# A change to a kernel

A Trainium2 kernel in raw Bass. Each change is traced through the code before it is run; then its result is given, and at the end why.

## The inputs

From the reference program:

~~~python
kernel_name = 'mk_flamingo_gated_d1_seqx_r8_66e871'
~~~

The reference program's inputs, by name, type and shape:

~~~text
x: float32 [8, 256, 128]
ctx_1024: float32 [8, 64, 128]
g_xattn: float32 [1]
g_ffn: float32 [1]
L0_xattn_Wq: float32 [128, 128]
L0_xattn_bq: float32 [128]
L0_xattn_Wk: float32 [128, 128]
L0_xattn_bk: float32 [128]
L0_xattn_Wv: float32 [128, 128]
L0_xattn_bv: float32 [128]
L0_xattn_Wo: float32 [128, 128]
L0_xattn_bo: float32 [128]
L0_ffn_w_router: float32 [128, 8]
L0_ffn_w1: float32 [8, 128, 512]
L0_ffn_b1: float32 [8, 512]
L0_ffn_w2: float32 [8, 512, 128]
L0_ffn_b2: float32 [8, 128]
~~~

## The kernel

This version passes the check below. Parts that the changes do not touch are left out, as marked.

~~~python
import concourse.bass as bass
import numpy as np
from concourse import mybir
from contextlib import ExitStack
F32 = mybir.dt.float32
BF16 = mybir.dt.bfloat16
I32 = mybir.dt.int32
U32 = mybir.dt.uint32
ALU = mybir.AluOpType
ACT = mybir.ActivationFunctionType
AX = mybir.AxisListType
P = 128
B, S, D = 8, 256, 128
N = 64
HEADS = 16
HD = D // HEADS
TOPK = 32
E_N = 8
F = 512
FC = F // P
TILES = B * S // P
PAIRS = HEADS // 2
VW = 2 * HD + 2
SCALE = float(HD) ** -0.5
NEG = -3.0e38
DROP = -float(2 ** 100)
HN = N // 2
HALF = TOPK // 2
DROPPED = P * HEADS * (N - TOPK)
EPS = 1e-5
# ... lines 31 to 37 stand in the diff
C_UPTO = C_EDGE + CT
C_UNIT = C_UPTO + E_N * E_N
C_BEFORE = C_UNIT + UNITS
C_W = C_BEFORE + P
LOOPS = ((4, 8), (10, 14))
FIRST_UNITS = 10
def build(nc, t):
    ctx = ExitStack()
    with ctx:
        def sb(name, shape, dt=F32):
            return ctx.enter_context(nc.sbuf_tensor(name, shape, dt))
        def ps(name, shape):
            return ctx.enter_context(nc.psum_tensor(name, shape, F32))
        def sem(name):
            return ctx.enter_context(nc.semaphore(name))
        x_all = sb("x_all", [P, TILES, D])
        const = sb("const", [P, C_W])
        ident = const[:, C_ID:C_ID + P]
# ... lines 56 to 60 left out
        ones_row = sb("ones_row", [1, P])
        ones_col = sb("ones_col", [P, 1])
# ... lines 63 to 66 left out
        wo = sb("wo", [P, D])
# ... lines 68 to 71 left out
        bv_row = sb("bv_row", [1, D])
        bo_row = sb("bo_row", [1, D])
        gates = sb("gates", [P, 2])
        tg = sb("tg", [P, 2])
        k_t = sb("k_t", [P, B, N])
        kb = sb("kb", [P, B, HEADS, N])
# ... lines 78 to 81 left out
        xn = sb("xn", [P, 2, D])
        xn_t = sb("xn_t", [P, 2, P])
# ... lines 84 to 90 stand in the diff
        limit = sb("limit", [P, HEADS])
        row_max = sb("row_max", [P, 2, HEADS])
        z_sb = sb("z_sb", [P, 2, PAIRS, P])
        drop = sb("drop", [P, 2, HEADS, N], BF16)
        count = sb("count", [P, 1])
        count_all = sb("count_all", [1, 1], I32)
        work = sb("work", [P, HEADS, N])
        work8 = sb("work8", [P, HEADS, 8])
        drop_id = sb("drop_id", [P, P], BF16)
        p_t = sb("p_t", [P, PAIRS, P])
        rden = sb("rden", [P, HEADS])
        cn = sb("cn", [P, D])
        c_t = sb("c_t", [P, P])
# ... lines 104 to 117 left out
        share_all = sb("share_all", [P, TILES])
        chosen = sb("chosen", [P, TILES, E_N], BF16)
        before = sb("before", [P, P], BF16)
        ones_bf = sb("ones_bf", [P, P], BF16)
        full = sb("full", [P, E_N, CT])
        n_units = sb("n_units", [P, E_N])
        upto = sb("upto", [P, E_N, E_N])
        last_unit = sb("last_unit", [P, E_N])
        first_unit = sb("first_unit", [P, E_N])
        place = sb("place", [P, CT, E_N])
        place_own = sb("place_own", [P, CT, E_N])
        slot_f = sb("slot_f", [P, CT])
        slot = sb("slot", [P, CHUNKS, CT], U32)
        past = sb("past", [1, UNITS, E_N])
# ... lines 132 to 144 stand in the diff
        ps_y01 = [ps(f"ps_y{i}", [P, 512]) for i in range(2)]
        ps_y = [b[:, 0:D] for b in ps_y01]
        ps_rank = ps_y01[0][:, D:D + CT * E_N].rearrange("p (t e) -> p t e", e=E_N)
        ps_total = ps_y01[0][:, D + CT * E_N:D + (CT + 1) * E_N]
        ps_front = ps("ps_front", [P, 512])
        ps_xt, ps_q, ps_xs = ps_front[:, 0:128], ps_front[:, 128:256], ps_front[:, 256:384]
        ps_att = ps("ps_att", [P, 512])
        ps_pv = ps_att[:, 0:PAIRS * VW].rearrange("p (j v) -> p j v", v=VW)
        ps_c = ps_x2 = ps_att[:, 144:272]
        ps_o = ps_att[:, 272:400]
        ps_l = ps_att[:, 400:408]
        ps_count = ps_att[0:1, 408:409]
        x_first, x_rest = sem("x_first"), sem("x_rest")
        w_q, w_kv, w_late, w_moe, consts_in = sem("w_q"), sem("w_kv"), sem("w_late"), sem("w_moe"), sem("consts_in")
        consts_set, gate_ready = sem("consts_set"), sem("gate_ready")
        k_mm, k_ready, kb_zero, kb_ready = sem("k_mm"), sem("k_ready"), sem("kb_zero"), sem("kb_ready")
        v_mm, vb_zero, v_ready = sem("v_mm"), sem("vb_zero"), sem("v_ready")
        st1_raw, st1, var1, rsq1, r1 = sem("st1_raw"), sem("st1"), sem("var1"), sem("rsq1"), sem("r1")
        xn_ready, xt_mm, xt_ready, q_mm, q_ready = sem("xn_ready"), sem("xt_mm"), sem("xt_ready"), sem("q_mm"), sem("q_ready")
        s_mm, s_ready = sem("s_mm"), sem("s_ready")
        paired, max_ready, negated = sem("paired"), sem("max_ready"), sem("negated")
        found, removed = sem("found"), sem("removed")
        crossed, limit_ready, drop_ready, z_ready = sem("crossed"), sem("limit_ready"), sem("drop_ready"), sem("z_ready")
        count_mm, count_read, drop_ok = sem("count_mm"), sem("count_read"), sem("drop_ok")
        drop_id_set, p_mm, pt_ready = sem("drop_id_set"), sem("p_mm"), sem("pt_ready")
        pv_mm, rden_ready, cn_ready, c_mm, ct_ready, o_mm = sem("pv_mm"), sem("rden_ready"), sem("cn_ready"), sem("c_mm"), sem("ct_ready"), sem("o_mm")
        x1_ready = sem("x1_ready")
        st2_raw, st2, var2, rsq2, r2 = sem("st2_raw"), sem("st2"), sem("var2"), sem("rsq2"), sem("r2")
        xn2_kept = sem("xn2_kept")
        xn2_ready, x2_mm, x2_ready, l_mm = sem("xn2_ready"), sem("x2_mm"), sem("x2_ready"), sem("l_mm")
        top_ready, dl_ready, el_ready, idx_ready = sem("top_ready"), sem("dl_ready"), sem("el_ready"), sem("idx_ready")
        share_a, idxf_ready, share_ready, chosen_ready = sem("share_a"), sem("idxf_ready"), sem("share_ready"), sem("chosen_ready")
# ... lines 177 to 233 stand in the diff
            return k is None or k - lag >= n
        @block.sync
        def _(sp):
            sp.dma_start(x_all[:, 0:2, :], t["x"][:, 0:2, :]).then_inc(x_first, 16)
            sp.dma_start(const[:], t["const"]).then_inc(consts_in, 16)
            sp.dma_start(wq[:], t["wq"]).then_inc(w_q, 16)
            sp.dma_start(bq[:], t["bq"]).then_inc(w_q, 16)
            sp.dma_start(x_all[:, 2:TILES, :], t["x"][:, 2:TILES, :]).then_inc(x_rest, 16)
            sp.wait_ge(zeros_set, 1)
# ... lines 243 to 282 stand in the diff
            nc.gpsimd.memset(ones_row[:], 1.0).then_inc(consts_set, 1)
            nc.gpsimd.memset(half_neg[:], -0.5).then_inc(consts_set, 1)
            nc.gpsimd.memset(ones_col[:], 1.0).then_inc(consts_set, 1)
# ... lines 286 to 301 left out
                nc.gpsimd.tensor_scalar(r_[:, 1:2], mv_[:, 0:1], r_[:, 0:1], -1.0, ALU.mult, ALU.mult).then_inc(r_sem, 1)
            def spread_keys(b):
# ... lines 304 to 314 stand in the diff
            def gather(ch):
                pool.wait_ge(y_out, 16 * UNITS * (ch + 1))
# ... lines 317 to 323 stand in the diff
                    spread_keys(0)
                if has(kk, 0):
                    pool.wait_ge(max_ready, k + 1)
                    if later(kk, 0, 2):
                        pool.wait_ge(p_mm, k - 1)
                    nc.gpsimd.tensor_tensor(z_sb[:, par].rearrange("p j (h n) -> p (j h) n", h=2), s_sb[:, par],
                                            row_max[:, par].unsqueeze(2).to_broadcast([P, HEADS, N]),
                                            ALU.subtract).then_inc(z_ready, 1)
                if has(kk, 2):
# ... lines 333 to 338 stand in the diff
                    for b in range(1, B):
                        spread_keys(b)
# ... lines 341 to 349 stand in the diff
        def _(act):
            act.dma_start(wk[:], t["wk"]).then_inc(w_kv, 16)
# ... lines 352 to 355 left out
            act.dma_start(gates[:], t["gates"]).then_inc(w_late, 16)
            act.dma_start(wo[:], t["wo"]).then_inc(w_late, 16)
            act.dma_start(bo_row[:], t["bo"]).then_inc(w_late, 16)
            act.dma_start(wr[:], t["wr"]).then_inc(w_late, 16)
            for free_two in (xs_ready, h_ready, y_ready):
                act.sem_inc(free_two, 2)
            def norm(xin, r_, out, r_sem, n, out_sem):
                act.wait_ge(r_sem, n + 1)
                nc.scalar.activation(out, xin, ACT.Identity, scale=r_[:, 0:1], bias=r_[:, 1:2]).then_inc(out_sem, 1)
# ... lines 365 to 409 stand in the diff
                if att:
                    act.wait_ge(p_mm, k)
                    if later(kk, 1, 1):
# ... lines 413 to 419 stand in the diff
                    act.wait_ge(c_mm, k)
# ... lines 421 to 438 stand in the diff
                    nc.scalar.activation(xn_t[:, par, :], ps_xt, ACT.Copy).then_inc(xt_ready, 1)
                    if kk == -2:
# ... lines 441 to 446 stand in the diff
                    for hh in range(2):
                        rows = slice(64 * hh, 64 * hh + 64)
                        src = ps_p[rows, :, :].rearrange("p b (j h d) -> p b j h d", h=2, d=HD)[:, :, :, hh, :]
                        nc.scalar.activation(vb[rows, :, :, hh * HD:hh * HD + HD], src, ACT.Copy).then_inc(v_ready, 1)
                    act.wait_ge(w_late, 64)
# ... lines 452 to 454 left out
            nc.scalar.activation(k_t[:], ps_s[:, 0:8, :], ACT.Identity, bias=bk[:]).then_inc(k_ready, 1)
            run(step, -2, TILES + 2)(act)
            act.wait_ge(y_out, 16 * UNITS)
# ... lines 458 to 473 stand in the diff
                nc.vector.tensor_copy(work[:], s_sb[:, par])
                with dve.Fori(0, TOPK // 8):
                    dve.drain()
                    for h in range(HEADS):
                        nc.vector.max(work8[:, h, :], work[:, h, :])
                    dve.drain()
                    for h in range(HEADS):
                        nc.vector.match_replace(work[:, h, :], work8[:, h, :], work[:, h, :], NEG)
                dve.drain()
                nc.vector.tensor_scalar(drop[:, par], work[:], NEG, None, ALU.is_gt)
                dve.drain()
            def check_ties(k, par, kk):
                if not has(kk, 1):
                    return
                nxt = (par + 1) % 2
                dve.wait_ge(count_read, k)
# ... lines 490 to 493 left out
                dve.sem_inc(drop_ok, 1)
            def dispatch(ch):
                p0 = 10 * ch + 1
                dve.wait_ge(rank_mm, ch + 1)
                nc.vector.tensor_tensor(full[:], ps_total.unsqueeze(2).to_broadcast([P, E_N, CT]),
                                        edges.unsqueeze(1).to_broadcast([P, E_N, CT]), ALU.is_gt).then_inc(plan, 1)
                dve.wait_ge(plan, p0)
                nc.vector.tensor_reduce(n_units[:], full[:], AX.X, ALU.add).then_inc(plan, 1)
                dve.wait_ge(plan, p0 + 1)
                nc.vector.tensor_tensor(upto[:], n_units[:].unsqueeze(1).to_broadcast([P, E_N, E_N]),
                                        upto_mask.rearrange("p (a b) -> p a b", b=E_N), ALU.mult).then_inc(plan, 1)
                dve.wait_ge(plan, p0 + 2)
                nc.vector.tensor_reduce(last_unit[:], upto[:], AX.X, ALU.add).then_inc(plan, 1)
                dve.wait_ge(plan, p0 + 3)
                nc.vector.tensor_tensor(first_unit[:], last_unit[:], n_units[:], ALU.subtract).then_inc(plan, 1)
                dve.wait_ge(plan, p0 + 4)
                nc.vector.scalar_tensor_tensor(place[:], first_unit[:].unsqueeze(1).to_broadcast([P, CT, E_N]), float(P),
                                               ps_rank, ALU.mult, ALU.add).then_inc(plan, 1)
                dve.wait_ge(plan, p0 + 5)
                nc.vector.tensor_tensor(place_own[:], place[:], chosen[:, ch * CT:ch * CT + CT, :], ALU.mult).then_inc(plan, 1)
                dve.wait_ge(plan, p0 + 6)
                nc.vector.tensor_reduce(slot_f[:], place_own[:], AX.X, ALU.add).then_inc(plan, 1)
                nc.vector.tensor_tensor(past[:], last_unit[0:1, :].unsqueeze(1).to_broadcast([1, UNITS, E_N]),
                                        unit_no[0:1, :].unsqueeze(2).to_broadcast([1, UNITS, E_N]), ALU.is_le).then_inc(plan, 1)
                dve.wait_ge(plan, p0 + 7)
                nc.vector.tensor_copy(slot[:, ch, :], slot_f[:]).then_inc(slot_ready, 1)
                dve.wait_ge(plan, p0 + 8)
                nc.vector.tensor_reduce(expert_f[:], past[:], AX.X, ALU.add).then_inc(plan, 1)
                dve.wait_ge(plan, p0 + 9)
                nc.vector.tensor_scalar(expert[:, ch, :], expert_f[:], float(E_N - 1), None, ALU.min).then_inc(expert_ready, 1)
# ... lines 524 to 550 stand in the diff
                    dve.nop(nofuse=True)
                    nc.vector.max(top8[:], ps_l).then_inc(top_ready, 1)
                    dve.wait_ge(top_ready, k - 1)
                    nc.vector.tensor_scalar(dl[:], top8[:], top8[:, 0:1], None, ALU.subtract).then_inc(dl_ready, 1)
                    nc.vector.max_index(idx8[:], top8[:], ps_l).then_inc(idx_ready, 1)
# ... lines 556 to 562 stand in the diff
                    dve.wait_ge(el_ready, k - 1)
                    nc.vector.reciprocal(share[:], esum[:]).then_inc(share_a, 1)
                    dve.wait_ge(idxf_ready, k - 1)
                    nc.vector.tensor_scalar(chosen[:, bass.ds(k - 2, 1), :].rearrange("p a e -> p (a e)"), iota8, idxf[:],
                                            None, ALU.is_equal).then_inc(chosen_ready, 1)
# ... lines 568 to 576 stand in the diff
                    if kk == 0:
                        dve.wait_ge(x_rest, 16)
                    if later(kk, -2, 2):
                        dve.wait_ge(r1, k + 1)
                    nc.vector.bn_stats(stats[:, par, :], x_all[:, bass.ds(k + 2, 1), :].rearrange("p a d -> p (a d)")
                                       ).then_inc(st1_raw, 1)
                    dve.wait_ge(st1_raw, k + 3)
                    dve.nop(nofuse=True)
                    nc.vector.bn_aggr(mv[:, par, :], stats[:, par, :]).then_inc(st1, 1)
# ... lines 586 to 592 stand in the diff
                    nc.vector.reciprocal(rden[:].rearrange("p (j h) -> p j h", h=2), den).then_inc(rden_ready, 1)
                    dve.wait_ge(rden_ready, k)
                    nc.vector.tensor_tensor(cn[:].rearrange("p (j h d) -> p j h d", h=2, d=HD),
# ... lines 596 to 612 stand in the diff
                        dve.wait_ge(gate_ready, 1)
                    x1 = x1_all[:, bass.ds(k - 1, 1), :].rearrange("p a d -> p (a d)")
                    nc.vector.scalar_tensor_tensor(x1, ps_o, tg[:, 0:1],
                                                   x_all[:, bass.ds(k - 1, 1), :].rearrange("p a d -> p (a d)"),
                                                   ALU.mult, ALU.add).then_inc(x1_ready, 1)
                if sel:
                    dve.wait_ge(limit_ready, k + 1)
                    if later(kk, 0, 2):
                        dve.wait_ge(p_mm, k - 1)
                    if later(kk, 0, 1):
                        dve.wait_ge(count_mm, k)
                    nc.vector.scalar_tensor_tensor(drop[:, par], s_sb[:, par], 0.0,
                                                   limit[:].unsqueeze(2).to_broadcast([P, HEADS, N]),
                                                   ALU.add, ALU.is_le, accum_out=count[:]).then_inc(drop_ready, 1)
# ... lines 627 to 637 left out
            nc.vector.tensor_scalar(drop_id[:], ident, DROP, None, ALU.mult).then_inc(drop_id_set, 1)
            nc.vector.tensor_copy(before[:], const[:, C_BEFORE:C_BEFORE + P]).then_inc(before_set, 1)
            run(step, -2, TILES + 2)(dve)
            dve.wait_ge(chosen_ready, TILES)
            dispatch(1)
            dve.wait_ge(share_ready, TILES)
# ... lines 644 to 646 left out
        def _(pe):
            def unit_rows(u, fronts):
                pe.wait_ge(xs_in[u.slot], u.uses * 16)
                pe.wait_ge(xs_ready, u.n + 2)
                pe.wait_ge(q_ready, fronts)
                nc.tensor.transpose(ps_xs, xs_ring[:, u.slot, :], ident).then_inc(xs_mm, 1)
            def unit_hidden(u):
                pe.wait_ge(w_in[u.slot], u.uses * 16)
# ... lines 655 to 674 stand in the diff
                    left = CT - 1 - tt
                    nc.tensor.matmul(ps_rank[:, tt + 1:CT, :], ones_bf[:],
                                     own[:, tt:tt + 1, :].to_broadcast([P, left, E_N]), start=False, stop=(left == 1))
                for tt in range(CT):
                    last = nc.tensor.matmul(ps_total, ones_bf[:], own[:, tt, :], start=(tt == 0), stop=(tt == CT - 1))
                last.then_inc(rank_mm, 1)
            def step(k, par, kk, half, units):
                nxt = (par + 1) % 2
                att, rou = has(kk, 1), has(kk, 2)
# ... lines 684 to 692 stand in the diff
                    unit_rows(u[0], fronts)
                if rou:
                    pe.wait_ge(xn2_ready, k - 1)
                    pe.wait_ge(count_read, k if kk is None or kk <= TILES else TILES)
                    nc.tensor.transpose(ps_x2, xn2[:, par, :], ident).then_inc(x2_mm, 1)
                    pe.wait_ge(x2_ready, k - 1)
# ... lines 699 to 706 stand in the diff
                    if kk == 1:
                        pe.wait_ge(drop_id_set, 1)
                    pe.wait_ge(s_ready, (k + 1) if kk is None or kk < TILES else TILES)
                    for j in range(PAIRS):
                        nc.tensor.matmul(ps_p[:, j, :], z_sb[:, nxt, j, :], ident, start=True, stop=False, is_transpose=True)
# ... lines 712 to 719 stand in the diff
                        pe.wait_ge(idx_ready, k - 1)
                    for j in range(PAIRS):
                        last = nc.tensor.matmul(ps_pv[:, j, :], p_t[:, j, :],
# ... lines 723 to 740 stand in the diff
                    if kk == -1:
                        pe.wait_ge(v_ready, 2)
                    if not att and later(kk, -1, 1):
                        pe.wait_ge(s_ready, k + 1)
                    for hh in range(2):
                        last = nc.tensor.matmul(ps_s[:, 8 * hh:8 * hh + 8, :], q_t[:, nxt, :],
# ... lines 747 to 758 stand in the diff
                        pe.wait_ge(q_ready, k + 2)
                    if units:
                        pe.wait_ge(xs_ready, units[-1].n + 3)
                    nc.tensor.transpose(ps_xt, xn[:, par, :], ident).then_inc(xt_mm, 1)
                    pe.wait_ge(xt_ready, k + 3)
# ... lines 764 to 769 stand in the diff
            nc.tensor.matmul(ps_s[:, 0:8, :], wk[:], ctx_t[:, :, 0, :], start=True, stop=True).then_inc(k_mm, 1)
            pe.wait_ge(consts_set, 4)
            pe.wait_ge(k_ready, 1)
            for b in range(B):
                nc.tensor.matmul(ps_p[:, b, :], ctx_t[:, b, :, :].rearrange("p a n -> p (a n)"), wv[:], start=True, stop=False)
                last = nc.tensor.matmul(ps_p[:, b, :], ones_row[:], bv_row[:], start=False, stop=True)
            last.then_inc(v_mm, 1)
            pe.wait_ge(consts_in, 16)
            run(step, -2, TILES + 2)(pe)
            rank(1)
            pe.wait_ge(expert_ready, 2)
            second_chunk(pe, lambda u: unit_rows(u, TILES), unit_hidden, unit_out)
# ... lines 782 to 825 left out
~~~

## The check

Each version is built for the chip and then run in the instruction-level simulator with its race detector on. The run must end, and the outputs must be finite and agree with the reference within bounds. A version can fail by a data race, a semaphore race, a deadlock, NaN or inf, wrong values, a read of memory that it has not written, or a refusal by the build. The simulator fills memory that was never written with NaN and refuses most reads of bytes that still belong to an earlier tile. The race detector takes semaphore waits and drains, with what follows from them, as order. Queue order serves between TensorE's matmuls and transposes, except in the row-tile case below; on another engine it does not order a compute instruction's write after an earlier compute instruction's read, whatever the distance. It also counts as data races, when nothing orders them, two engines on one PSUM bank and 32-partition quadrant, reads included; two matmuls from different row tiles of one tiling mode into one bank and quadrant; and two Pool instructions in which different Q7 cores both read or both write the same 16 partitions, the cores being counted from each operand's start partition. A wait on an engine's compute instruction covers its earlier compute instructions. Most reads of SBUF or PSUM bytes last written under another tensor's name are refused, padding included.

## Change 1, to the kernel above

~~~diff
--- before.py
+++ after.py
@@ -31,7 +31,8 @@
 CHUNKS = 2
 CT = TILES // CHUNKS
 UNITS = CT + E_N - 1
-RING = 4
+RINGS = (4, 5)
+PLACES = ((0, 1, 2, 3), (4, 5, 6, 7, 8))
 WW = 2 * F + FC + D
 C_ID, C_HM, C_IOTA = 0, 128, 144
 C_EDGE = C_IOTA + E_N
@@ -84,7 +85,7 @@
         q_t = sb("q_t", [P, 2, P])
         s_sb = sb("s_sb", [P, 2, HEADS, N])
         hi = sb("hi", [P, HEADS, HN])
-        pairs = sb("pairs", [P, 2 * HEADS, HN])
+        pairs = sb("pairs", [P, 2, 2 * HEADS, HN])
         rest = sb("rest", [P, 2 * HEADS, HN])
         ranks = sb("ranks", [P, 2 * HEADS, HALF])
         cross = sb("cross", [P, HEADS, HALF])
@@ -132,13 +133,12 @@
         expert_f = sb("expert_f", [1, UNITS])
         expert = sb("expert", [1, CHUNKS, UNITS], I32)
         zeros = sb("zeros", [P, D])
-        w_ring = sb("w_ring", [P, RING, WW])
-        xs_ring = sb("xs_ring", [P, RING, D])
+        w_ring = sb("w_ring", [P, sum(RINGS), WW])
+        xs_ring = sb("xs_ring", [P, sum(RINGS), D])
         xs_t = sb("xs_t", [P, 2, P])
         h_t = sb("h_t", [P, 2, FC, P])
         y_all = sb("y_all", [P, UNITS, D])
         y_back = sb("y_back", [P, CHUNKS, CT, D])
-        o_sb = sb("o_sb", [P, CHUNKS, CT, D])
         ps_s = ps("ps_s", [P, HEADS, N])
         ps_p = ps_s[:].rearrange("p (j h) n -> p j (h n)", h=2)
         ps_h = [ps(f"ps_h{i}", [P, FC, P]) for i in range(2)]
@@ -177,57 +177,50 @@
         rank_mm, plan = sem("rank_mm"), sem("plan")
         slot_ready, expert_ready, scattered, cleared = sem("slot_ready"), sem("expert_ready"), sem("scattered"), sem("cleared")
         zeros_set, before_set = sem("zeros_set"), sem("before_set")
-        w_in = [sem(f"w_in{i}") for i in range(RING)]
-        xs_in = [sem(f"xs_in{i}") for i in range(RING)]
+        w_in = [sem(f"w_in{i}") for i in range(sum(RINGS))]
+        xs_in = [sem(f"xs_in{i}") for i in range(sum(RINGS))]
         xs_mm, xs_ready, h_mm, h_ready, y_mm, y_ready = (sem("xs_mm"), sem("xs_ready"), sem("h_mm"), sem("h_ready"),
                                                         sem("y_mm"), sem("y_ready"))
         y_out, out_ready, stored = sem("y_out"), sem("out_ready"), sem("stored")
-        y_in = [sem(f"y_in{ch}") for ch in range(CHUNKS)]
+        y_in = [[sem(f"y_in{ch}_{tt}") for tt in range(CT)] for ch in range(CHUNKS)]
         block = ctx.enter_context(nc.Block())
         class Unit:
-            def __init__(self, chunk, j, slot, turn):
-                self.chunk, self.j, self.slot = chunk, j, slot
-                self.n = j + chunk * UNITS
-                self.uses = turn + 1 + chunk * len(range(slot, UNITS, RING))
+            def __init__(self, chunk, turn, r, even=0):
+                self.chunk, self.slot, self.uses = chunk, PLACES[chunk][r], turn + 1
+                self.j = turn * RINGS[chunk] + r
+                self.n = self.j + chunk * UNITS
+                self.par = even if type(turn) is not int else self.n % 2
+        def unit(chunk, j):
+            return Unit(chunk, j // RINGS[chunk], j % RINGS[chunk])
         def run(step_of, first, last):
             def go(eng):
                 def peeled(k):
                     j = 2 * (k - FIRST_UNITS)
-                    js = range(j, UNITS if k == TILES else j + 2) if FIRST_UNITS <= k <= TILES else ()
-                    step_of(k, k % 2, k, k // 2, [Unit(0, j, j % RING, j // RING) for j in js])
+                    js = range(j, UNITS if k == TILES + 1 else j + 2) if FIRST_UNITS <= k else ()
+                    step_of(k, k % 2, k, k // 2, [unit(0, j) for j in js])
                 k = first
                 for a, b in LOOPS:
                     for k in range(k, min(a, last)):
                         peeled(k)
                     with eng.Fori(a // 2, b // 2) as i:
                         for par in range(2):
-                            slots = range(2 * par, 2 * par + 2) if a >= FIRST_UNITS else ()
+                            cs = range(2 * (par - FIRST_UNITS), 2 * (par - FIRST_UNITS) + 2) if a >= FIRST_UNITS else ()
                             step_of(i * 2 + par, par, None, i,
-                                    [Unit(0, i * 4 - 2 * FIRST_UNITS + u, u, i - FIRST_UNITS // 2) for u in slots])
+                                    [Unit(0, i + c // RINGS[0], c % RINGS[0], c % 2) for c in cs])
                     k = b
                 for k in range(k, last):
                     peeled(k)
             return go
         def second_chunk(eng, rows, hidden, out):
-            def unit(j):
-                return Unit(1, j, j % RING, j // RING)
-            rows(unit(0))
-            rows(unit(1))
-            hidden(unit(0))
-            turns = (UNITS - 2) // RING
-            with eng.Fori(0, turns) as i:
-                def in_turn(j):
-                    return Unit(1, i * RING + j, j % RING, i + j // RING)
-                for j in range(RING):
-                    rows(in_turn(j + 2))
-                    hidden(in_turn(j + 1))
-                    out(in_turn(j))
-            for j in range(turns * RING, UNITS):
+            rows(unit(1, 0))
+            rows(unit(1, 1))
+            hidden(unit(1, 0))
+            for j in range(UNITS):
                 if j + 2 < UNITS:
-                    rows(unit(j + 2))
+                    rows(unit(1, j + 2))
                 if j + 1 < UNITS:
-                    hidden(unit(j + 1))
-                out(unit(j))
+                    hidden(unit(1, j + 1))
+                out(unit(1, j))
         def has(k, lag):
             return k is None or 0 <= k - lag < TILES
         def later(k, lag, n):
@@ -243,40 +236,46 @@
             for ch in range(CHUNKS):
                 sp.dma_start(t["xs"][ch].rearrange("(j p) d -> p j d", p=P),
                              zeros[:].unsqueeze(1).to_broadcast([P, UNITS, D])).then_inc(cleared, 16)
-            def load(u):
-                e = sp.value_load(expert[0:1, u.chunk, bass.ds(u.j, 1)], min_val=0, max_val=E_N - 1)
+            def unit_expert(u):
+                return sp.value_load(expert[0:1, u.chunk, bass.ds(u.j, 1)], min_val=0, max_val=E_N - 1)
+            def load_weights(u, e):
                 sp.dma_start(w_ring[:, u.slot, :], t["w"][bass.ds(e, 1), :, :].rearrange("a p n -> (a p) n")
                              ).then_inc(w_in[u.slot], 16)
+            def load_rows(u):
                 sp.dma_start(xs_ring[:, u.slot, :], t["xs"][u.chunk][bass.ds(u.j * P, P), :]).then_inc(xs_in[u.slot], 16)
-            def store_then_load(u, more):
+            def first_loads(ch):
+                sp.wait_ge(expert_ready, ch + 1)
+                for r in range(RINGS[ch]):
+                    load_weights(unit(ch, r), unit_expert(unit(ch, r)))
+                sp.wait_ge(scattered, 16 * CT * (ch + 1))
+                for r in range(RINGS[ch]):
+                    load_rows(unit(ch, r))
+            def store_then_load(u, ahead):
+                if ahead:
+                    e = unit_expert(ahead)
                 sp.wait_ge(y_ready, u.n + 3)
                 sp.dma_start(t["ys"][u.chunk][bass.ds(u.j * P, P), :],
                              y_all[:, bass.ds(u.j, 1), :].rearrange("p a d -> p (a d)")).then_inc(y_out, 16)
-                if more:
-                    load(Unit(u.chunk, u.j + RING, u.slot, 0))
-            def first_loads(ch):
-                sp.wait_ge(expert_ready, ch + 1)
-                sp.wait_ge(scattered, 16 * CT * (ch + 1))
-                for j in range(RING):
-                    load(Unit(ch, j, j, 0))
+                if ahead:
+                    load_weights(ahead, e)
+                    load_rows(ahead)
+            def stores_and_loads(ch):
+                ring = RINGS[ch]
+                turns = (UNITS - ring) // ring
+                with sp.Fori(0, turns) as i:
+                    for r in range(ring):
+                        store_then_load(Unit(ch, i, r), Unit(ch, i + 1, r))
+                for j in range(turns * ring, UNITS):
+                    store_then_load(unit(ch, j), unit(ch, j + ring) if j + ring < UNITS else None)
             first_loads(0)
-            with sp.Fori(LOOPS[1][0] // 2, LOOPS[1][1] // 2) as i:
-                for u in range(RING):
-                    store_then_load(Unit(0, i * RING - 2 * FIRST_UNITS + u, u, 0), True)
-            for j in range(2 * (LOOPS[1][1] - FIRST_UNITS), UNITS):
-                store_then_load(Unit(0, j, j % RING, 0), j + RING < UNITS)
+            stores_and_loads(0)
             first_loads(1)
-            turns = (UNITS - RING) // RING
-            with sp.Fori(0, turns) as i:
-                for u in range(RING):
-                    store_then_load(Unit(1, i * RING + u, u, 0), True)
-            for j in range(turns * RING, UNITS):
-                store_then_load(Unit(1, j, j % RING, 0), j + RING < UNITS)
+            stores_and_loads(1)
             for ch in range(CHUNKS):
-                for tt in range(CT):
-                    sp.wait_ge(out_ready, ch * CT + tt + 1)
-                    sp.dma_start(t["out"][:, ch * CT + tt, :], o_sb[:, ch, tt, :]).then_inc(stored, 16)
-            sp.wait_ge(stored, 16 * TILES)
+                for tt in range(0, CT, 2):
+                    sp.wait_ge(out_ready, ch * CT + tt + 2)
+                    sp.dma_start(t["out"][:, ch * CT + tt:ch * CT + tt + 2, :], y_back[:, ch, tt:tt + 2, :]).then_inc(stored, 16)
+            sp.wait_ge(stored, 16 * TILES // 2)
         @block.gpsimd
         def _(pool):
             nc.gpsimd.memset(zeros[:], 0.0).then_inc(zeros_set, 1)
@@ -304,11 +303,11 @@
                 nc.gpsimd.tensor_tensor(kb[:, b, :, :], k_t[:, b, :].unsqueeze(1).to_broadcast([P, HEADS, N]),
                                         head_mask.unsqueeze(2).to_broadcast([P, HEADS, N]),
                                         ALU.mult).then_inc(kb_ready, 1)
-            def scatter(ch):
+            def scatter(ch, tiles):
                 pool.wait_ge(cleared, 16 * CHUNKS)
                 pool.wait_ge(slot_ready, ch + 1)
                 pool.wait_ge(xn2_kept, CT * (ch + 1))
-                for tt in range(CT):
+                for tt in tiles:
                     nc.gpsimd.indirect_dma_start(
                         t["xs"][ch], bass.IndirectOffsetOnAxis(slot[:, ch, tt:tt + 1], 0),
                         xn2_all[:, ch * CT + tt, :], None).then_inc(scattered, 16)
@@ -317,7 +316,7 @@
                 for tt in range(CT):
                     nc.gpsimd.indirect_dma_start(
                         y_back[:, ch, tt, :], None, t["ys"][ch],
-                        bass.IndirectOffsetOnAxis(slot[:, ch, tt:tt + 1], 0)).then_inc(y_in[ch], 16)
+                        bass.IndirectOffsetOnAxis(slot[:, ch, tt:tt + 1], 0)).then_inc(y_in[ch][tt], 16)
             def step(k, par, kk, half, units):
                 if kk == -2:
                     pool.wait_ge(k_ready, 1)
@@ -333,6 +332,8 @@
                     pool.wait_ge(xn2_ready, k - 1)
                     nc.gpsimd.tensor_copy(xn2_all[:, bass.ds(k - 2, 1), :].rearrange("p a d -> p (a d)"), xn2[:, par, :]
                                           ).then_inc(xn2_kept, 1)
+                if kk == CT + 1:
+                    scatter(0, range(CT // 2))
                 if has(kk, -2):
                     rsqrt(st1, var1, rsq1, r1, mv[:, par, :], rstd[:, par, :], k + 2)
                 if kk == -2:
@@ -341,9 +342,9 @@
                 if has(kk, 1):
                     rsqrt(st2, var2, rsq2, r2, mv2[:], rstd2[:], k - 1)
                 if kk == CT + 1:
-                    scatter(0)
+                    scatter(0, range(CT // 2, CT))
             run(step, -2, TILES + 2)(pool)
-            scatter(1)
+            scatter(1, range(CT))
             gather(0)
             gather(1)
         @block.scalar
@@ -365,45 +366,33 @@
             def unit_rows(u):
                 act.wait_ge(xs_mm, u.n + 1)
                 act.wait_ge(h_mm, u.n + 1)
-                nc.scalar.activation(xs_t[:, u.slot % 2, :], ps_xs, ACT.Copy).then_inc(xs_ready, 1)
+                nc.scalar.activation(xs_t[:, u.par, :], ps_xs, ACT.Copy).then_inc(xs_ready, 1)
             def unit_hidden(u):
                 act.wait_ge(h_mm, u.n + 3)
                 act.wait_ge(y_mm, u.n + 1)
                 for c in range(FC):
-                    last = nc.scalar.activation(h_t[:, u.slot % 2, c, :], ps_h[u.slot % 2][:, c, :], ACT.Relu,
+                    last = nc.scalar.activation(h_t[:, u.par, c, :], ps_h[u.par][:, c, :], ACT.Relu,
                                                 bias=w_ring[:, u.slot, 2 * F + c:2 * F + c + 1])
                 last.then_inc(h_ready, 1)
             def unit_out(u):
                 act.wait_ge(y_mm, u.n + 3)
-                nc.scalar.activation(y_all[:, bass.ds(u.j, 1), :].rearrange("p a d -> p (a d)"), ps_y[u.slot % 2], ACT.Copy
+                nc.scalar.activation(y_all[:, bass.ds(u.j, 1), :].rearrange("p a d -> p (a d)"), ps_y[u.par], ACT.Copy
                                      ).then_inc(y_ready, 1)
             def step(k, par, kk, half, units):
                 nxt = (par + 1) % 2
                 sel, att, rou = has(kk, 0), has(kk, 1), has(kk, 2)
                 u = units + [None] * (3 - len(units))
-                if att:
-                    act.wait_ge(count_mm, k)
-                    if later(kk, 1, 1):
-                        act.wait_ge(drop_ok, k - 1)
-                    nc.scalar.activation(count_all[:], ps_count, ACT.Copy).then_inc(count_read, 1)
                 if u[0]:
                     unit_rows(u[0])
                 if rou:
                     if later(kk, 2, 1):
                         act.wait_ge(xn2_kept, k - 2)
                     norm(x1_all[:, bass.ds(k - 2, 1), :], rstd2, xn2[:, par, :], r2, k - 2, xn2_ready)
-                if sel:
-                    act.wait_ge(paired, 2 * k + 1)
-                    if later(kk, 0, 1):
-                        act.wait_ge(found, 4 * k)
-                    nc.scalar.activation(pairs[:, HEADS:2 * HEADS, :], hi[:], ACT.Copy, scale=-1.0).then_inc(negated, 1)
                 if rou:
                     act.wait_ge(x2_mm, k - 1)
                     nc.scalar.activation(xn2_t[:], ps_x2, ACT.Copy).then_inc(x2_ready, 1)
                 if u[0]:
                     unit_hidden(u[0])
-                if u[1]:
-                    unit_rows(u[1])
                 if rou:
                     act.wait_ge(dl_ready, k - 1)
                     nc.scalar.activation(el[:], dl[:], ACT.Exp, accum_out=esum[:]).then_inc(el_ready, 1)
@@ -413,7 +402,13 @@
                         act.wait_ge(pv_mm, k - 1)
                     nc.scalar.activation(p_t[:], ps_p, ACT.Exp, scale=SCALE).then_inc(pt_ready, 1)
                 if u[1]:
-                    unit_hidden(u[1])
+                    unit_rows(u[1])
+                if has(kk, -1):
+                    act.wait_ge(s_mm, k + 2)
+                    if later(kk, -1, 2):
+                        act.wait_ge(z_ready, k)
+                        act.wait_ge(drop_ok, k)
+                    nc.scalar.activation(s_sb[:, nxt], ps_s[:], ACT.Copy).then_inc(s_ready, 1)
                 if u[0]:
                     unit_out(u[0])
                 if att:
@@ -421,18 +416,6 @@
                     if later(kk, 1, 1):
                         act.wait_ge(o_mm, k - 1)
                     nc.scalar.activation(c_t[:], ps_c, ACT.Copy).then_inc(ct_ready, 1)
-                if has(kk, -1):
-                    act.wait_ge(s_mm, k + 2)
-                    if later(kk, -1, 2):
-                        act.wait_ge(z_ready, k)
-                        act.wait_ge(drop_ok, k)
-                    nc.scalar.activation(s_sb[:, nxt], ps_s[:], ACT.Copy).then_inc(s_ready, 1)
-                if u[1]:
-                    unit_out(u[1])
-                if u[2]:
-                    unit_rows(u[2])
-                    unit_hidden(u[2])
-                    unit_out(u[2])
                 if has(kk, -2):
                     norm(x_all[:, bass.ds(k + 2, 1), :], rstd[:, par, :], xn[:, par, :], r1, k + 2, xn_ready)
                     act.wait_ge(xt_mm, k + 3)
@@ -441,6 +424,24 @@
                         act.wait_ge(w_q, 32)
                     act.wait_ge(q_mm, k + 3)
                     nc.scalar.activation(q_t[:, par, :], ps_q, ACT.Identity, bias=bq[:]).then_inc(q_ready, 1)
+                if has(kk, -1):
+                    act.wait_ge(paired, 2 * k + 3)
+                    if later(kk, -1, 2):
+                        act.wait_ge(removed, 2 * k)
+                    nc.scalar.activation(pairs[:, nxt, HEADS:2 * HEADS, :], hi[:], ACT.Copy, scale=-1.0).then_inc(negated, 1)
+                if u[1]:
+                    unit_hidden(u[1])
+                if sel:
+                    act.wait_ge(count_mm, k + 1)
+                    if later(kk, 0, 1):
+                        act.wait_ge(drop_ok, k)
+                    nc.scalar.activation(count_all[:], ps_count, ACT.Copy).then_inc(count_read, 1)
+                if u[1]:
+                    unit_out(u[1])
+                if u[2]:
+                    unit_rows(u[2])
+                    unit_hidden(u[2])
+                    unit_out(u[2])
                 if kk == -2:
                     act.wait_ge(v_mm, 1)
                     act.wait_ge(vb_zero, 3)
@@ -458,16 +459,16 @@
             second_chunk(act, unit_rows, unit_hidden, unit_out)
         @block.vector
         def _(dve):
-            def find(k, r, side):
-                src = rest if r else pairs
+            def find(k, par, r, side):
+                src = rest[:] if r else pairs[:, par]
                 for g in range(side * HEADS, side * HEADS + HEADS):
                     last = nc.vector.max(ranks[:, g, 8 * r:8 * r + 8], src[:, g, :])
                 last.then_inc(found, 1)
-            def remove(k, side):
+            def remove(k, par, side):
                 dve.wait_ge(found, 4 * k + 1 + side)
                 dve.nop(nofuse=True)
                 for g in range(side * HEADS, side * HEADS + HEADS):
-                    last = nc.vector.match_replace(rest[:, g, :], ranks[:, g, 0:8], pairs[:, g, :], NEG)
+                    last = nc.vector.match_replace(rest[:, g, :], ranks[:, g, 0:8], pairs[:, par, g, :], NEG)
                 last.then_inc(removed, 1)
             def drop_exactly(par):
                 dve.drain()
@@ -524,27 +525,16 @@
             def combine(ch):
                 for tt in range(CT):
                     tile = ch * CT + tt
-                    if tt == 0:
-                        dve.wait_ge(y_in[ch], 16 * CT)
-                    nc.vector.scalar_tensor_tensor(o_sb[:, ch, tt, :], y_back[:, ch, tt, :], share_all[:, tile:tile + 1],
+                    dve.wait_ge(y_in[ch][tt], 16)
+                    nc.vector.scalar_tensor_tensor(y_back[:, ch, tt, :], y_back[:, ch, tt, :], share_all[:, tile:tile + 1],
                                                    x1_all[:, tile, :], ALU.mult, ALU.add).then_inc(out_ready, 1)
             def step(k, par, kk, half, units):
                 nxt = (par + 1) % 2
                 sel, att, rou, fr = has(kk, 0), has(kk, 1), has(kk, 2), has(kk, -2)
                 if sel:
-                    dve.wait_ge(s_ready, k + 1)
-                    if later(kk, 0, 1):
-                        dve.wait_ge(negated, k)
-                    nc.vector.tensor_tensor(hi[:], s_sb[:, par, :, 0:HN], s_sb[:, par, :, HN:N], ALU.max).then_inc(paired, 1)
-                    nc.vector.tensor_tensor(pairs[:, 0:HEADS, :], s_sb[:, par, :, 0:HN], s_sb[:, par, :, HN:N], ALU.min
-                                            ).then_inc(paired, 1)
-                    dve.wait_ge(paired, 2 * k + 1)
-                    if later(kk, 0, 2):
-                        dve.wait_ge(z_ready, k - 1)
-                    nc.vector.tensor_reduce(row_max[:, par], hi[:], AX.X, ALU.max).then_inc(max_ready, 1)
                     dve.wait_ge(paired, 2 * k + 2)
                     dve.nop(nofuse=True)
-                    find(k, 0, 0)
+                    find(k, par, 0, 0)
                 check_ties(k, par, kk)
                 if rou:
                     dve.wait_ge(l_mm, k - 1)
@@ -556,7 +546,7 @@
                 if sel:
                     dve.wait_ge(negated, k + 1)
                     dve.nop(nofuse=True)
-                    find(k, 0, 1)
+                    find(k, par, 0, 1)
                 if rou:
                     dve.wait_ge(idx_ready, k - 1)
                     nc.vector.tensor_copy(idxf[:], idx8[:, 0:1]).then_inc(idxf_ready, 1)
@@ -568,9 +558,11 @@
                     dve.wait_ge(share_a, k - 1)
                     nc.vector.tensor_scalar(share_all[:, bass.ds(k - 2, 1)], share[:], tg[:, 1:2], None, ALU.mult
                                             ).then_inc(share_ready, 1)
+                if kk == CT + 1:
+                    dispatch(0)
                 if sel:
-                    remove(k, 0)
-                    remove(k, 1)
+                    remove(k, par, 0)
+                    remove(k, par, 1)
                 if fr:
                     if kk == -2:
                         dve.wait_ge(x_first, 16)
@@ -586,7 +578,7 @@
                 if sel:
                     dve.wait_ge(removed, 2 * k + 1)
                     dve.nop(nofuse=True)
-                    find(k, 1, 0)
+                    find(k, par, 1, 0)
                 if att:
                     dve.wait_ge(pv_mm, k)
                     den = ps_pv[:, :, 2 * HD:VW]
@@ -596,17 +588,28 @@
                                             ps_pv[:, :, 0:2 * HD].rearrange("p j (h d) -> p j h d", h=2),
                                             rden[:].rearrange("p (j h) -> p j h", h=2).unsqueeze(3).to_broadcast([P, PAIRS, 2, HD]),
                                             ALU.mult).then_inc(cn_ready, 1)
-                if kk == CT + 1:
-                    dispatch(0)
                 if sel:
                     dve.wait_ge(removed, 2 * k + 2)
                     dve.nop(nofuse=True)
-                    find(k, 1, 1)
+                    find(k, par, 1, 1)
                     dve.wait_ge(found, 4 * k + 4)
                     nc.vector.scalar_tensor_tensor(cross[:], ranks[:, HEADS:2 * HEADS, :], -1.0, ranks[:, 0:HEADS, :],
                                                    ALU.mult, ALU.min).then_inc(crossed, 1)
+                if has(kk, -1):
+                    low, high = s_sb[:, nxt, :, 0:HN], s_sb[:, nxt, :, HN:N]
+                    dve.wait_ge(s_ready, k + 2)
+                    if later(kk, -1, 1):
+                        dve.wait_ge(negated, k + 1)
+                    nc.vector.tensor_tensor(hi[:], low, high, ALU.max).then_inc(paired, 1)
+                if sel:
                     dve.wait_ge(crossed, k + 1)
                     nc.vector.tensor_reduce(limit[:], cross[:], AX.X, ALU.max).then_inc(limit_ready, 1)
+                if has(kk, -1):
+                    nc.vector.tensor_tensor(pairs[:, nxt, 0:HEADS, :], low, high, ALU.min).then_inc(paired, 1)
+                    dve.wait_ge(paired, 2 * k + 3)
+                    if later(kk, -1, 2):
+                        dve.wait_ge(z_ready, k)
+                    nc.vector.tensor_reduce(row_max[:, nxt], hi[:], AX.X, ALU.max).then_inc(max_ready, 1)
                 if att:
                     dve.wait_ge(o_mm, k)
                     if kk == 1:
@@ -655,20 +658,21 @@
                 pe.wait_ge(h_ready, u.n + 1)
                 pe.wait_ge(xs_ready, u.n + 3)
                 for c in range(FC):
-                    last = nc.tensor.matmul(ps_h[u.slot % 2][:, c, :], w_ring[:, u.slot, c * P:c * P + P],
-                                            xs_t[:, u.slot % 2, :], start=True, stop=True)
+                    last = nc.tensor.matmul(ps_h[u.par][:, c, :], w_ring[:, u.slot, c * P:c * P + P],
+                                            xs_t[:, u.par, :], start=True, stop=True)
                 last.then_inc(h_mm, 1)
             def unit_out(u):
                 pe.wait_ge(y_ready, u.n + 1)
                 pe.wait_ge(h_ready, u.n + 3)
-                y = ps_y[u.slot % 2]
+                y = ps_y[u.par]
                 for c in range(FC):
-                    nc.tensor.matmul(y, h_t[:, u.slot % 2, c, :], w_ring[:, u.slot, F + c * D:F + c * D + D],
+                    nc.tensor.matmul(y, h_t[:, u.par, c, :], w_ring[:, u.slot, F + c * D:F + c * D + D],
                                      start=(c == 0), stop=False)
                 nc.tensor.matmul(y, ones_row[:], w_ring[0:1, u.slot, 2 * F + FC:WW], start=False, stop=True).then_inc(y_mm, 1)
             def rank(ch):
                 pe.wait_ge(chosen_ready, CT * (ch + 1))
                 pe.wait_ge(before_set, 1)
+                pe.wait_ge(y_ready, UNITS * ch + 2)
                 own = chosen[:, ch * CT:ch * CT + CT, :]
                 nc.tensor.matmul(ps_rank, before[:], own, start=True, stop=False)
                 for tt in range(CT - 1):
@@ -684,9 +688,6 @@
                 att_batch, next_batch = (half - 1 + par, half + par) if kk is None else ((kk - 1) // 2, (kk + 1) // 2)
                 fronts = k + 2 if kk is None else min(kk + 2, TILES)
                 u = units + [None] * (3 - len(units))
-                if att:
-                    pe.wait_ge(drop_ready, k)
-                    nc.tensor.matmul(ps_count, count[:], ones_col[:], start=True, stop=True).then_inc(count_mm, 1)
                 if u[0]:
                     if kk == FIRST_UNITS:
                         pe.wait_ge(expert_ready, 1)
@@ -699,8 +700,6 @@
                     nc.tensor.matmul(ps_l, xn2_t[:], wr[:], start=True, stop=True).then_inc(l_mm, 1)
                 if u[0]:
                     unit_hidden(u[0])
-                if u[1]:
-                    unit_rows(u[1], fronts)
                 if att:
                     pe.wait_ge(drop_ok, k)
                     pe.wait_ge(z_ready, k)
@@ -712,8 +711,10 @@
                         last = nc.tensor.matmul(ps_p[:, j, :], drop[:, nxt, 2 * j:2 * j + 2, :].rearrange("p h n -> p (h n)"),
                                                 drop_id[:], start=False, stop=True)
                     last.then_inc(p_mm, 1)
+                if kk == CT + 1:
+                    rank(0)
                 if u[1]:
-                    unit_hidden(u[1])
+                    unit_rows(u[1], fronts)
                 if att:
                     pe.wait_ge(pt_ready, k)
                     if later(kk, 1, 1):
@@ -723,18 +724,6 @@
                                                 vb[:, bass.ds(att_batch, 1), j, :].rearrange("p a v -> p (a v)"),
                                                 start=True, stop=True)
                     last.then_inc(pv_mm, 1)
-                if kk == CT + 1:
-                    rank(0)
-                if u[0]:
-                    unit_out(u[0])
-                if att:
-                    pe.wait_ge(cn_ready, k)
-                    nc.tensor.transpose(ps_c, cn[:], ident).then_inc(c_mm, 1)
-                    pe.wait_ge(ct_ready, k)
-                    if kk == 1:
-                        pe.wait_ge(w_late, 64)
-                    nc.tensor.matmul(ps_o, c_t[:], wo[:], start=True, stop=False)
-                    nc.tensor.matmul(ps_o, ones_row[:], bo_row[:], start=False, stop=True).then_inc(o_mm, 1)
                 if has(kk, -1):
                     pe.wait_ge(q_ready, k + 2)
                     pe.wait_ge(kb_ready, B if kk is None or kk > 1 else next_batch + 1)
@@ -747,12 +736,16 @@
                                                 kb[:, bass.ds(next_batch, 1), 8 * hh:8 * hh + 8, :].rearrange("p a h n -> p (a h n)"),
                                                 start=True, stop=True)
                     last.then_inc(s_mm, 1)
-                if u[1]:
-                    unit_out(u[1])
-                if u[2]:
-                    unit_rows(u[2], fronts)
-                    unit_hidden(u[2])
-                    unit_out(u[2])
+                if u[0]:
+                    unit_out(u[0])
+                if att:
+                    pe.wait_ge(cn_ready, k)
+                    nc.tensor.transpose(ps_c, cn[:], ident).then_inc(c_mm, 1)
+                    pe.wait_ge(ct_ready, k)
+                    if kk == 1:
+                        pe.wait_ge(w_late, 64)
+                    nc.tensor.matmul(ps_o, c_t[:], wo[:], start=True, stop=False)
+                    nc.tensor.matmul(ps_o, ones_row[:], bo_row[:], start=False, stop=True).then_inc(o_mm, 1)
                 if has(kk, -2):
                     pe.wait_ge(xn_ready, k + 3)
                     if later(kk, -2, 1):
@@ -764,6 +757,17 @@
                     if kk == -2:
                         pe.wait_ge(w_q, 32)
                     nc.tensor.matmul(ps_q, wq[:], xn_t[:, par, :], start=True, stop=True).then_inc(q_mm, 1)
+                if u[1]:
+                    unit_hidden(u[1])
+                if has(kk, 0):
+                    pe.wait_ge(drop_ready, k + 1)
+                    nc.tensor.matmul(ps_count, count[:], ones_col[:], start=True, stop=True).then_inc(count_mm, 1)
+                if u[1]:
+                    unit_out(u[1])
+                if u[2]:
+                    unit_rows(u[2], fronts)
+                    unit_hidden(u[2])
+                    unit_out(u[2])
             pe.sem_inc(h_mm, 2)
             pe.sem_inc(y_mm, 2)
             pe.wait_ge(w_kv, 80)
~~~

### Trace

1. The hunks in order.
   - `RING` becomes `RINGS = (4, 5)` with `PLACES`.
   - `pairs` gains a parity dimension. `w_ring` and `xs_ring` get 9 slots. `o_sb` goes.
   - `w_in`/`xs_in` become 9 semaphores each, and `y_in` one per tile.
   - `Unit`, `run` and `second_chunk` are re-indexed.
   - SP splits loads into weights and rows, and stores two output tiles per DMA from `y_back`.
   - Pool splits `scatter(0)`.
   - ACT reorders: `s_sb`, `negated` and `count_all` move.
   - DVE makes `hi`, low `pairs` and `row_max` one step early, moves `dispatch(0)` and combines in place.
   - PE moves `rank(0)`, the scores, the second unit and the count matmul.

2. Indices. TILES = 16, CT = 8, UNITS = 15. Peeled steps give k=16 units 12, 13 and k=17 `range(14, 15)`, so `u[2]` stays empty. In the loop, i runs 5, 6. For par 0, c = -20, -19 gives c//4 = -5 and c%4 = 0, 1; for par 1, c = -18, -17 gives -5 and 2, 3. Thus i=5 yields units 0..3 and i=6 yields 4..7, `even` = 0,1,0,1, matching n%2. Chunk 1 starts at n=15, parity 1, after n=14, parity 0. Alternation holds.

3. SP ring. For ring 4, turns = 2: stores 0..7 load 4..11, then 8, 9, 10 load 12, 13, 14. For ring 5, turns = 2: stores 0..9 load 5..14, then 10..14 load nothing. Could a load overwrite a slot in use? `sp.wait_ge(y_ready, u.n + 3)`, with 2 pre-added, means ACT has copied unit n's y. That follows PE's last read of the slot and ACT's earlier bias read. One DMA at a time counts on each slot semaphore, and PE has passed the old value before the next is issued. Chunk 1 uses slots 4..8, which chunk 0 never touches. Closed.

4. Space. `w_ring` adds 5*4624 = 23120 B, `xs_ring` 2560, `pairs` 4096; `o_sb` frees 8192, so growth is about 21.6 KB. The large tensors come to about 180 KB and the small ones to less than 20 KB, against about 208 KiB usable as the Trainium skill's SBUF page gives it. That is more than 5 KiB clear. The named semaphores come to roughly 120 of the 256 on the core, of which some are reserved.

5. Early pairing on DVE. In step k, tile k+1 is paired: counts 2k+3 and 2k+4, and the next step waits `2 * k + 2` with its own k, which agrees. `hi` is overwritten: ACT's read of tile k is closed by `dve.wait_ge(negated, k + 1)`. DVE's own `row_max` read of `hi` is not ordered by the queue, but the wait `found, 4 * k + 4` is on a later DVE instruction and covers it. At k=-1 there is no earlier tile. `row_max[:, nxt]` waits `z_ready` k, i.e. Pool's tile k-1, from k=1 on.

6. `pairs[:, nxt]`. Its previous contents are tile k-1. DVE's low half is rewritten after the waits of step k on `removed` and `found`, which cover tile k-1's reads. ACT's high half waits `removed, 2 * k`; tile k-1's second increment is 2(k-1)+2 = 2k, exactly. At k=0 `later` is false and slot 1 is fresh. ACT's read of `hi` waits `paired, 2 * k + 3`, the max alone, which is all it needs. The step-k find of the high half waits `negated, k + 1`, given by ACT in step k-1.

7. `s_sb[:, nxt]`. The old tile k-1 is read by Pool (`z_ready` k) and DVE (`drop_ok` k). The latter follows `count_read` k, hence `count_mm` and `drop_ready` k, so pairing and drop reads are included. The new tile is read after `s_ready` k+2.

8. Count matmul in bank `ps_att`. Does PE write it while DVE or ACT reads that bank? It waits `drop_ready, k + 1`; the DVE drop follows x1's read of `ps_o`, and the wait covers earlier DVE reads. ACT's `ps_c` and `ps_x2` reads are closed by `ct_ready` and `x2_ready`. Afterwards ACT reads `ps_count`; PE's next writer in step k+1 is the x2 transpose, which waits `count_read` at its own k, equal to tile k-1's count. At k=1 no routing exists and the first writer is pv; PE has waited `drop_ok` 1, which follows `count_read` 1. At k=17 the wait is 16, and x1 of step 16 is closed through `xn2_ready` 16. `count` is rewritten after `count_mm` k and `count_all` after `drop_ok` k.

9. Score and front banks. `ps_s` and `ps_p` share bytes. The score matmul now comes right after pv, which waited `pt_ready` k, so ACT's exp has read. ACT's order is exp, rows of u1, scores, out of u0, c; PE's is p, rows of u1, pv, scores, out of u0, c. For `ps_front`, `unit_rows(u[1], fronts)` waits `q_ready` k+2, since step k's front comes later; the front then waits `xs_ready, units[-1].n + 3`, given by ACT's rows of u1 before its norm. At k=14..17 no front exists. Count and second-unit order agree on both engines.

10. Deadlock at k=9. DVE reaches `dispatch(0)` after `chosen_ready` 8 and waits `rank_mm` 1. PE issues `rank(0)` after p, which needs `drop_ok` 9 (earlier on DVE), `z_ready` 9 and `s_ready` 10 (both from step 8). `pe.wait_ge(y_ready, UNITS * ch + 2)` is 2, already given. Pool waits for `slot_ready` 1 before step 9's rsqrt; dispatch needs no rsqrt of that step. The cycle does not form. `rank(1)` waits 17, unit 14's copy, which frees the shared `ps_y` bank from ACT; PE's next bank write follows `expert_ready`, after DVE's reads.

11. At k=-1: PE scores tile 0 after `q_ready` 1 and `v_ready` 2; ACT copies; DVE pairs; ACT negates at `paired` 1. At k=0 PE's count needs `drop_ready` 1, whose DVE chain needs scores of tile 1 already issued. No cycle.

12. Tail. `y_in[ch][tt]` receives one DMA, waited at 16. The combine reads and writes the same `y_back` elements, and SP stores tiles tt, tt+1 after `out_ready` ch*8+tt+2. Eight stores give 128 = `16 * TILES // 2`. `y_all` reuse is held by ACT's `y_out` 240. Both scatter halves reach 128 before rows are loaded, and `scatter(1)` waits `slot_ready` 2, which lies behind `rank(1)` and so behind those loads.

13. Weighing. No fault survives. The riskiest new access is the early overwrite of the single `hi`, closed by `dve.wait_ge(negated, k + 1)` with the `found` wait; next is the moved count matmul, closed by `drop_ready` and `count_read`. The forecast is that the version passes; the remaining risk lies in lines left out.

Verdict before the run: it passes the check (chance of passing: 85 in 100).

### Result

The version passed the check.

## Why change 1 passed

A near version failed with a data race:

~~~text
PsumBankConflict: PSUM bank conflict (core 0): Activation READ(ps_y0) and the earlier PE WRITE(ps_y0) both use PSUM bank 4, partitions 0-31, and nothing orders them: the earlier instruction is PE instruction #743 and engine Activation is only synchronized with PE instructions through #727.
Prior Instruction I-5897 :  PE Matmult out=[dt.float32@ps_y0_set+192:[[512, 128], [1, 8]]] in=[dt.bfloat16@chosen_set+120:[[128, 128], [1, 8]], dt.bfloat16@ones_bf_set:[[128, 128], [1, 128]]] start_tensor_calc=False stop_tensor_calc=True tile_size=(128, 128) tile_position=(0, 0)  update:S[rank_mm]++1
[cut]
~~~

From that version to this one:

~~~diff
--- before.py
+++ after.py
@@ -673,4 +673,5 @@
                 pe.wait_ge(chosen_ready, CT * (ch + 1))
                 pe.wait_ge(before_set, 1)
+                pe.wait_ge(y_ready, UNITS * ch + 2)
                 own = chosen[:, ch * CT:ch * CT + CT, :]
                 nc.tensor.matmul(ps_rank, before[:], own, start=True, stop=False)
~~~

The place that could most easily break is `rank(1)`. `ps_total` and `ps_rank` lie in `ps_y01[0]`, the bank that holds the second-layer output of every even unit. Unit 14 has `n` = 14, parity 0, and the change moves it from step 16 to step 17 (`UNITS if k == TILES + 1`). There PE runs `unit_out` for it and goes straight on to `rank(1)`, while ACT may still be copying `ps_y[0]`.

`pe.wait_ge(y_ready, UNITS * ch + 2)` closes this. For `ch` = 1 it waits for 17: two from `act.sem_inc(free_two, 2)` plus fifteen copies, unit 14's the last.

The near version lacks that line. Its message names PE #743, a matmul on `chosen_set+120` (tile 15, so the last of `rank(1)`) that increments `rank_mm`. ACT is synchronized only through #727, 16 earlier; `rank` issues 1 + 7 + 8 = 16 matmuls. The ACT read is therefore likely unit 14's, after `y_mm` 17.

In the earlier kernel unit 14 sat in step 16. PE's step-17 `pe.wait_ge(xn2_ready, k - 1)` then followed ACT's copy.

The deciding rule, in the check's text and the message, is that two engines on one bank and quadrant need an order. The Trainium skill's PSUM page calls the overlap a hardware error.

The trace in hindsight. The forecast was right. Step 10 decided it: "`rank(1)` waits 17, unit 14's copy, which frees the shared `ps_y` bank from ACT". The near run shows that this wait is needed. Step 2 had already placed unit 14 alone in step 17 with parity 0. Step 13 ranked the `hi` overwrite as riskiest, and no run tests that line by removing it. Step 4's total partly rests on left-out declarations; the build's acceptance settles the space doubt. The run also settles the deadlock questions of steps 10 and 11 for the simulator.

To carry over. When a change moves the last unit of a pipeline to a later step, check what else writes its PSUM bank right after. Count whether a wait there covers the other engine's final read, since a wait placed for another purpose, here the next step's `xn2_ready`, may have covered it only by position.
